# A change to a kernel

A Trainium2 kernel in raw Bass for eight cores. Each change is traced through the code before it is run; then its result is given, and at the end why.

## The inputs

The reference program's inputs, by name, type and shape, before any split over the cores:

~~~text
L0_attn_x: float32 [4, 512, 512]
L0_attn_Wqk_w: float32 [128, 512]
L0_attn_Wqk_b: float32 [128]
L0_attn_Wv_w: float32 [64, 512]
L0_attn_Wv_b: float32 [64]
L0_attn_Wo_w: float32 [512, 64]
L0_attn_Wo_b: float32 [512]
L0_ffn_base_W: float32 [512, 512]
L0_ffn_base_b: float32 [512]
L0_ffn_router_W: float32 [15, 512]
L0_ffn_router_b: float32 [15]
L0_ffn_A: float32 [8, 16, 512]
L0_ffn_B: float32 [8, 512, 16]
L0_ffn_expert_map: int32 [15]
L0_c: float32 [4, 512]
L0_wmod: float32 [512, 3072]
L1_attn_wq: float32 [512, 512]
L1_attn_wk: float32 [512, 128]
L1_attn_wv: float32 [512, 128]
L1_attn_wo: float32 [512, 512]
L1_ffn_W: float32 [512, 512]
L1_ffn_b: float32 [512]
L1_ffn_Wq: float32 [256, 512]
L1_ffn_Wk: float32 [256, 512]
L1_ffn_A: float32 [8, 16, 512]
L1_ffn_Bm: float32 [8, 512, 16]
L1_c: float32 [4, 512]
L1_wmod: float32 [512, 3072]
~~~

## The kernel

This version passes the check below. Parts that the changes do not touch are left out, as marked.

~~~python
import concourse.bass as bass
from concourse import mybir
from contextlib import ExitStack
F32 = mybir.dt.float32
F32R = mybir.dt.float32r
BF16 = mybir.dt.bfloat16
I32 = mybir.dt.int32
ALU = mybir.AluOpType
ACT = mybir.ActivationFunctionType
AX = mybir.AxisListType
CORES = 8
P = 128
D = 512
N = 512
TT = N // P
CH = D // P
OWN = P // 2
NQ = TT * OWN
UT = NQ // P
EPS = 1e-5
GATE_MIN = 0.25
NEG = -1e30
BIG = 3e38
# ... lines 24 to 30 stand in the diff
BLK = 32
STACK = 3 * BLK
JW = 4
HALF = P // 2
# ... lines 35 to 37 left out
PAD = VALS - HD0
# ... lines 39 to 46 left out
         [(2 * s + j, kt) for s in range(1, H0 // 2) for kt in range(TT) for j in range(2)]
# ... lines 48 to 61 stand in the diff
    def add(job, bank, reads=1):
        n, r = jobs.get(bank, 0), reads_done.get(bank, 0)
        table[job] = (bank, n, r, r + reads)
        jobs[bank], reads_done[bank] = n + 1, r + reads
    add("mod0.0", "A"), add("mod0.1", "T")
    for c, bank in enumerate(("X0", "X1", "X2", "K0")):
# ... lines 68 to 74 left out
    for _, what, *which in BETWEEN0:
        add(f"mx0.{which[0]}" if what == "mx" else f"{what}{which[0]}.{which[1]}", "T")
    add("pv0", "A", 2)
    for j, bank in enumerate(("K2", "K0")):
# ... lines 79 to 85 stand in the diff
        add(f"t1.{c}", bank)
    add("ar0.0", "X2", 2), add("ar0.1", "K2", 2)
# ... lines 88 to 94 stand in the diff
    add("sk1.0", "X0", 2), add("sq1.0.0", "X2"), add("sq1.0.1", "X1")
# ... lines 96 to 102 left out
        if what in ("mx", "sq"):
# ... lines 104 to 107 left out
        bank = ("A", "X2")[quad % 2]
# ... lines 109 to 112 left out
    for u, bank in enumerate(("X0", "X1")):
        add(f"nt1.3.{u}", bank, 2)
# ... lines 115 to 121 stand in the diff
    return table
def ahead0(unit):
# ... lines 124 to 126 left out
JOBS = job_table()
GATES = (2, 5)
# ... lines 129 to 131 left out
def build(nc, t):
    with ExitStack() as ctx:
        def sb(name, shape, dt=F32):
            return ctx.enter_context(nc.sbuf_tensor(name, shape, dt))
        def sem(name):
            return ctx.enter_context(nc.semaphore(name))
        x = sb("x", [P, TT, D])
        xq = sb("xq", [P, UT, D])
# ... lines 140 to 145 left out
        vals = sb("vals", [P, PAD + TT * KV * HALF])
# ... lines 147 to 153 stand in the diff
        wsum = sb("wsum", [P, 2, D])
        wqk0 = sb("wqk0", [P, CH, P])
# ... lines 156 to 161 left out
        wv1 = sb("wv1", [P, CH, P])
        wq1 = sb("wq1", [P, CH, D])
        wo1 = sb("wo1", [P, CH, D])
# ... lines 165 to 167 left out
        bv = sb("bv", [P, H0 * HD0])
        brout = sb("brout", [P, NMAP])
# ... lines 170 to 175 stand in the diff
        maskk_f = sb("maskk_f", [P, P])
        maskk = sb("maskk", [P, P], BF16)
# ... lines 178 to 184 stand in the diff
        c_in = sb("c_in", [P, 2 * CH])
        c_e = sb("c_e", [P, 2 * CH])
        silu = sb("silu", [P, 2 * CH])
        modc = sb("modc", [P, 2, 6, CH])
        gsign = sb("gsign", [P, D], BF16)
        gate = sb("gate", [P, 2, D])
# ... lines 191 to 214 left out
        qk_hi, qk_lo = hTR, hTL
# ... lines 216 to 221 stand in the diff
        ps = {k: ctx.enter_context(nc.psum_tensor(k, [P, 512], F32)) for k in BANKS}
# ... lines 223 to 231 stand in the diff
        s_rows = sem("max_rows_set")
# ... lines 233 to 238 stand in the diff
        s_bn, s_stats, s_var, s_rstd, s_xn = sem("bn"), sem("stats"), sem("vareps"), sem("rstd"), sem("xn")
        s_shift, s_xn_last = sem("norm_shift"), sem("xn_last")
        s_mhi, s_mlo = sem("max_high"), sem("max_low")
        s_pv = sem("values_done")
# ... lines 243 to 245 left out
        def bank(job):
            return ps[JOBS[job][0]]
        def free(eng, job):
            b, _, r, _ = JOBS[job]
            if r:
                eng.wait_ge(read[b], r)
        def filled(eng, job):
            b, n, _, _ = JOBS[job]
            eng.wait_ge(full[b], n + 1)
        def drained(eng, job, short=0):
            b, _, _, r = JOBS[job]
            eng.wait_ge(read[b], r - short)
        def fill(job):
            return full[JOBS[job][0]]
        def drain(job):
            return read[JOBS[job][0]]
# ... lines 262 to 276 left out
        def _(sp):
            def chunks(w):
                return w.rearrange("(c p) n -> p c n", p=P)
            def row_to_all(dst, v, s):
                sp.dma_start(dst, v.rearrange("(a n) -> a n", a=1).to_broadcast([P, v.shape[0]])).then_inc(s, 16)
# ... lines 282 to 293 stand in the diff
            sp.dma_start(consts[:, :], t["consts"]).then_inc(ld["consts"], 16)
            for q in range(TT):
                sp.dma_start(x[:, q, :], t["x"][q * P:(q + 1) * P, :]).then_inc(ld[f"x{q}"], 16)
            load_mod(0, 0)
# ... lines 298 to 318 stand in the diff
            sp.dma_start(wq1[:, :, :], chunks(t["wq1"])).then_inc(ld["kvq1"], 16)
            sp.dma_start(wv1[:, :, :], chunks(t["wv1"])).then_inc(ld["kvq1"], 16)
            wo_rows = t["wo1"].rearrange("(pr a half p) n -> pr p half a n", pr=2, a=2, half=2)
# ... lines 322 to 329 stand in the diff
            row_to_all(bias[:, :], t["b1"], ld["bias1"])
            filled(sp, "y1.3")
            sp.dma_start(wB[:, :], t["wB1"]).then_inc(ld["b1"], 16)
            for q in range(TT):
# ... lines 334 to 339 stand in the diff
            sp.dma_start(wA1[:, :, :], chunks(t["wA1"])).then_inc(ld["a1"], 16)
            for u in range(UT):
                parts = column_parts(u)
# ... lines 343 to 347 left out
        def _(gp):
# ... lines 349 to 355 left out
            gp.memset(ones[:, :], 1.0).then_inc(s_init, 1)
            gp.memset(pick[:, :, :].bitcast(F32), 0.0).then_inc(s_init, 1)
            gp.memset(mpad[:, :, :].bitcast(F32), 0.0).then_inc(s_init, 1)
            gp.memset(vals[:, :], 0.0).then_inc(s_init, 1)
# ... lines 360 to 365 stand in the diff
                gp.tensor_tensor(vareps[:, q:q + 1], mv[:, q, 1:2], epscol[:, :], ALU.add).then_inc(s_var, 1)
                gp.wait_ge(s_var, n + 1)
                gp.tensor_tensor(rstd[:, q:q + 1], vareps[:, q:q + 1], half[:, :], ALU.pow).then_inc(s_rstd, 1)
                if q == XN_TILES[p]:
# ... lines 370 to 387 stand in the diff
                gp.tensor_tensor(gbias[:, :], bias[:, :], gate[:, 1, :], ALU.mult).then_inc(s_bg, 1)
            def split(w, hi, lo, made, s_hi, s_lo):
                for c in range(CH):
                    gp.tensor_copy(hi[:, c, :], w[:, c, :]).then_inc(s_hi, 1)
                for c in range(CH):
                    gp.wait_ge(s_hi, made + c + 1)
                    gp.tensor_tensor(lo[:, c, :], w[:, c, :], hi[:, c, :].bitcast(F32), ALU.subtract).then_inc(s_lo, 1)
# ... lines 395 to 406 stand in the diff
            split(wbase, w_hi, w_lo, 0, s_whi, s_wlo)
# ... lines 408 to 417 left out
            gp.wait_ge(s_bg, 1)
            gp.wait_ge(s_xn, XN_AT[2])
            gp.wait_ge(s_xn_last, 1)
            for q in range(TT):
# ... lines 422 to 432 stand in the diff
            gp.wait_ge(s_wg, 2 * CH + 1)
            drained(gp, "y1.3")
            split(wbase, w_hi, w_lo, CH, s_whi, s_wlo)
            gp.wait_ge(ld["b1"], 16)
# ... lines 437 to 447 left out
            gp.wait_ge(s_bg, 2)
            for u in range(UT):
# ... lines 450 to 456 stand in the diff
            return modc[:, layer, kind, :], modc[:, layer, kind + 1, :]
        def scale_made(eng, p):
            for kind in (3 * (p % 2), 3 * (p % 2) + 1):
                drained(eng, f"mod{p // 2}.{kind}")
        @block.scalar
        def _(act):
            def modulation(layer, kind):
                job = f"mod{layer}.{kind}"
# ... lines 465 to 476 stand in the diff
                filled(act, f"t{p}.{c}")
                act.activation(hT[:, c, :], bank(f"t{p}.{c}")[:, :], ACT.Identity,
                               scale=scale[:, c:c + 1], bias=shift[:, c:c + 1]).then_inc(drain(f"t{p}.{c}"), 1)
# ... lines 480 to 492 left out
            def copy(dst, job, src):
                act.activation(dst, src, ACT.Copy).then_inc(drain(job), 1)
# ... lines 495 to 519 left out
            def maxima0(i):
# ... lines 521 to 524 left out
            for u in range(UNITS0):
                if u >= SLOTS:
# ... lines 527 to 537 stand in the diff
                copy(oT0[0:HALF, half], f"ob0.{j}", bank(f"ob0.{j}")[0:HALF, 0:N // 2])
            normalised(1, x)
            for c in (0, 2):
# ... lines 541 to 554 stand in the diff
                filled(act, f"q1.{i}")
                copy(qp_hi[:, 2 * i:2 * i + 2, :], f"q1.{i}", bank(f"q1.{i}")[:, :].rearrange("p (g n) -> p g n", g=2))
            def queries(g):
                if g % 2:
                    queries_high(g // 2)
            def key_stack1(layer, g):
                filled(act, f"sk1.{g}")
                key_stack(1, f"sk1.{g}", (2 * g, 2 * g + 1), head_rows1)
            def query_stack1(g, i):
# ... lines 564 to 575 left out
            def maxima1(g, pr):
# ... lines 577 to 579 left out
            def raw_sums(quad, parts=1):
                job, w = f"pv1.{quad}", N // parts
                filled(act, job)
# ... lines 583 to 589 stand in the diff
                     bank(job)[:, 0:blocks * P].rearrange("p (t a n) -> p t a n", t=blocks, a=2))
            maxima1(0, 0)
            for u in range(UNITS1):
# ... lines 593 to 600 left out
                filled(act, f"e1.{u}")
# ... lines 602 to 608 stand in the diff
# ... lines 609 to 612 left out
            def modulated3(c):
# ... lines 614 to 616 left out
# ... lines 617 to 626 stand in the diff
                filled(act, f"s{u}")
                copy(qs[:, u, :], f"s{u}", bank(f"s{u}")[:, 0:E * DK])
            act.wait_ge(s_lg, 2)
            act.activation(lg[:, 0:UT, 0:E], lg[:, 0:UT, 0:E], ACT.Exp, scale=float(DK) ** -0.5).then_inc(s_ex, 1)
# ... lines 631 to 633 left out
        def _(dve):
            steps = [0]
            def step(ins):
                ins.then_inc(s_step, 1)
                steps[0] += 1
                dve.wait_ge(s_step, steps[0])
# ... lines 640 to 666 left out
            def modulated(p, c, src, dst, job):
# ... lines 668 to 670 left out
                dve.tensor_scalar(dst, src, scale[:, c:c + 1], shift[:, c:c + 1], ALU.mult, ALU.add).then_inc(drain(job), 1)
            def maxima_split(n, buffer, m, heads, before):
                if before:
                    filled(dve, before)
# ... lines 675 to 701 stand in the diff
            dve.reciprocal(c_e[:, :], c_e[:, :]).then_inc(s_silu, 1)
            dve.wait_ge(s_silu, 2)
            dve.tensor_tensor(silu[:, :], c_in[:, :], c_e[:, :], ALU.mult).then_inc(s_silu, 1)
            dve.memset(fours[:, :], 4.0).then_inc(s_fours, 1)
            dve.memset(oT0[H0 * HD0:H0 * HD0 + 1, :], 1.0).then_inc(s_const, 1)
            dve.wait_ge(s_init, 8)
            for b in (0, 1, 4, 6):
# ... lines 709 to 715 stand in the diff
            filled(dve, "qk0")
            drained(dve, "qk0", 1)
            dve.scalar_tensor_tensor(out=part_lo, in0=bank("qk0")[:, :], scalar=bqk, in1=part_hi.bitcast(F32),
                                     op0=ALU.add, op1=ALU.subtract).then_inc(drain("qk0"), 1)
# ... lines 720 to 724 left out
            parts = [(layer, GATES[kind] if what == "gate" else kind, c)
                     for _, what, layer, kind in [job for job in BETWEEN0 if job[1] != "mx"] for c in range(CH)]
            for n in range(UNITS0):
# ... lines 728 to 730 left out
                dve.tensor_reduce(mcol[:, s % 2, k, qt:qt + 1], bank(job)[:, :], AX.X, ALU.max, negate=True)\
# ... lines 732 to 737 stand in the diff
                        .then_inc(drain("v0"), 1)
                if n == TT - 1 or n % (2 * TT) == 2 * TT - 1:
# ... lines 740 to 742 left out
                    if s == 0:
# ... lines 744 to 761 stand in the diff
                rec = srec[:, turn, 0:n].rearrange("p (b h) -> p b h", h=heads)
                filled(dve, job)
                dve.reciprocal(rec, src[:, :, heads:, 0]).then_inc(drain(job), 1)
                drained(dve, job, len(dsts))
                each = 2 * blocks // len(dsts)
                for i, dst in enumerate(dsts):
                    b = slice(i * each, (i + 1) * each)
                    dve.tensor_tensor(dst, src[:, b, 0:heads, :], rec[:, b, :, None].to_broadcast([P, each, heads, w]), ALU.mult)                        .then_inc(drain(job), 1)
            for j in range(2):
# ... lines 771 to 783 stand in the diff
                                  brout[:, None, :].to_broadcast([P, 2, NMAP]), ALU.add).then_inc(drain(f"ar0.{j}"), 1)
# ... lines 785 to 792 left out
            for q in range(TT):
                ins = dve.max(top[:, q, :], lg[:, q, 0:NMAP])
# ... lines 795 to 797 left out
            for q in range(TT):
                ins = dve.match_replace(out=rest[:, q, 0:NMAP], in_to_replace=top[:, q, :], in_values=lg[:, q, 0:NMAP],
# ... lines 800 to 805 stand in the diff
            for q in range(TT):
                ins = dve.scalar_tensor_tensor(out=hw[:, q, :].rearrange("p (e r) -> p e r", e=E),
                                               in0=ar[q // 2][:, q % 2, 0:E * R].rearrange("p (e r) -> p e r", e=E),
                                               scalar=lrec[:, q:q + 1], in1=wexp[:, q, :, None].to_broadcast([P, E, R]),
# ... lines 810 to 826 stand in the diff
                            bank("sq1.0.1")[0:STACK, :].rearrange("p (a t n) -> p t a n", a=2, t=TT)).then_inc(drain("sq1.0.1"), 1)
            def normalised1(quad, job, first, blocks):
                if quad == 2:
# ... lines 830 to 837 stand in the diff
# ... lines 838 to 850 left out
                if n % (nq // 2) == nq // 2 - 1:
                    drained(dve, f"x1.{n - 1}")
# ... lines 853 to 863 stand in the diff
            dve.wait_ge(ld["xq"], 32)
            norm(3, xq, [f"y2.{u}" for u in range(UT)])
# ... lines 866 to 889 left out
            for u in range(UT):
                dve.wait_ge(s_xb, TT + u + 1)
                filled(dve, f"y3.{u}")
                for part in column_parts(u):
                    dve.tensor_tensor(xq[:, u, part], xq[:, u, part], bank(f"y3.{u}")[:, part], ALU.add).then_inc(drain(f"y3.{u}"), 1)
        @block.tensor
        def _(pe):
# ... lines 897 to 911 stand in the diff
# ... lines 912 to 916 left out
            def keep_clock(job, products):
                free(pe, job)
                for _ in range(products):
                    pe.matmul(bank(job)[:, 0:P], ident[:, :], ident[:, :], start=True, stop=True)
# ... lines 921 to 928 stand in the diff
                        if q == 0:
                            free(pe, job)
# ... lines 931 to 936 stand in the diff
# ... lines 937 to 940 left out
            Q_HI, Q_LO, K_HI, K_LO = 0, 2, 4, 3
# ... lines 942 to 945 left out
            def key_stack(layer, s):
                job = f"sk{layer}.{s}"
                free(pe, job)
                first = H0 * HD0 if layer == 0 else 0
                stack(bank(job)[0:STACK, :], K_HI, K_LO, first + s * BLK, part_hi, part_lo).then_inc(fill(job), 1)
            def query_stack1(g, i):
# ... lines 952 to 983 left out
            def values0(p):
# ... lines 985 to 989 left out
                for j in range(2):
                    h = 2 * s + j
                    unit = ORDER0.index((h, kt))
                    drained(pe, f"e0.{unit}")
                    at = PAD + (kt * H0 + h) * HALF - s * HD0
                    mm = pe.matmul(bank("pv0")[j * HALF:(j + 1) * HALF, :], vals[:, at:at + HALF], slot(unit), start=(p == 0), stop=last)
                mm.then_inc(fill("pv0") if last else s_pv, 1)
            pe.wait_ge(s_init, 8)
# ... lines 998 to 1007 stand in the diff
                mm = pe.matmul(bank("qk0")[:, :], wqk0[:, c, :], hT[:, c, :], start=(c == 0), stop=(c == CH - 1))
            mm.then_inc(fill("qk0"), 1)
# ... lines 1010 to 1020 left out
            first = [("sq0.0", Q_HI, Q_LO, 0), ("sk0.0", K_HI, K_LO, H0 * HD0)]
# ... lines 1022 to 1049 left out
            for j in range(2):
# ... lines 1051 to 1057 stand in the diff
                free(pe, f"ob0.{j}")
# ... lines 1059 to 1075 left out
            def wide_low(dst, tokens, lo, wh, last):
                for c in range(CH):
# ... lines 1078 to 1084 stand in the diff
                if q % 2 == 0:
                    free(pe, job)
# ... lines 1087 to 1098 left out
            for q in range(TT):
                free(pe, f"y1.{q}")
                wide_high(bank(f"y1.{q}")[:, :], slice(q * P, (q + 1) * P), hTR, w_hi, w_lo)
# ... lines 1102 to 1109 stand in the diff
                    free(pe, "w1")
                    for at in range(TT):
                        mm = pe.transpose(bank("w1")[:, at * P:(at + 1) * P], hw[:, at, :], ident[:, :])
                    mm.then_inc(fill("w1"), 1)
                elif q == 2:
                    pe.wait_ge(s_wg, CH + 1)
                    drained(pe, "w1")
# ... lines 1117 to 1123 stand in the diff
            for c in range(CH):
# ... lines 1125 to 1177 left out
            def key_major1(n):
# ... lines 1179 to 1186 left out
                pe.matmul(dst[:, :, 0, :], identb[:, :], maskk[:, None, :].to_broadcast([P, n_pr, 2 * OWN]),
                          start=False, stop=True).then_inc(fill(job), 1)
            def values1(kh, kt):
                quad, j = kh // PER1, kh % PER1
# ... lines 1191 to 1197 stand in the diff
                    if block == kt:
                        drained(pe, f"e1.{kh * len(KM1) + n}")
                at = PAD + (kt * KV + kh) * HALF - j * HD1
# ... lines 1201 to 1205 left out
                if kt == TT - 1:
                    mm.then_inc(fill(job) if done else s_pv, 1)
            def raw_turned(job, short, raw_job, first, blocks):
# ... lines 1209 to 1215 stand in the diff
                for i in range(blocks):
                    mm = pe.transpose(bank(job)[:, i * P:(i + 1) * P], on[:, first + i, :], ident[:, :])
                mm.then_inc(fill(job), 1)
            for n in range(ahead1(-1)):
# ... lines 1220 to 1224 left out
                elif n in (4, 5):
# ... lines 1226 to 1232 stand in the diff
                    query_major1(n)
# ... lines 1234 to 1263 left out
                turned_back(f"ob1.1.{j}", j * TT // UT, TT // UT)
# ... lines 1265 to 1275 stand in the diff
                    if u == 0 and c < 2:
                        free(pe, job)
# ... lines 1278 to 1371 left out
~~~

## The check

Each version is built for the chip and then run in the instruction-level simulator with its race detector on. The run must end, and the outputs must be finite and agree with the reference within bounds. A version can fail by a data race, a semaphore race, a deadlock, NaN or inf, wrong values, a read of memory that it has not written, or a refusal by the build. The simulator fills memory that was never written with NaN and refuses most reads of bytes that still belong to an earlier tile.

## Change 1, to the kernel above

~~~diff
--- before.py
+++ after.py
@@ -24,7 +24,8 @@
 NMAP = 15
 E, R, DK = 8, 16, 32
 LORA_SCALE0 = 2.0
-RING = 2
+RING = 3
+CHUNKED = 2
 H0, HD0 = 8, 8
 KV, REP, HD1 = 8, 4, 16
 STEPS = 4
@@ -48,14 +49,18 @@
 PAIRS0 = [(s, kt) for s in range(H0 // 2) for kt in range(TT)]
 PAIR_AT = {ORDER0.index((2 * s + 1, kt)): p for p, (s, kt) in enumerate(PAIRS0)}
 LAG = 2
-BETWEEN0 = [(3, "mx", 1), (6, "mx", 2), (7, "gate", 0, 0), (11, "gate", 0, 1), (14, "mx", 3), (15, "mod", 0, 3),
-            (19, "mod", 0, 4), (22, "mx", 4), (23, "mod", 1, 0)]
+BETWEEN0 = [(3, "mx", 1), (6, "mx", 2), (7, "gate", 0, 0), (10, "gate", 0, 1), (14, "mx", 3), (15, "mod", 0, 3),
+            (19, "mod", 0, 4), (22, "mx", 4)]
+PART0 = 10
+GATE0 = {20: 0, 25: 1}
+GATE1 = {16: 0, 23: 1}
 NORM1 = {16: 0, 28: 1, 40: 2}
 RAW1 = {14: 0, 26: 1, 38: 2}
 BACK1 = 32
 UNITS1 = KV * len(KM1)
-BETWEEN1 = [(0, "q", 2), (1, "mx", 0, 1), (1, "q", 3), (4, "sk", 1, 2), (5, "sq", 2, 0), (6, "sq", 2, 1),
-            (8, "mx", 1, 0), (9, "sk", 1, 3), (10, "mx", 1, 1), (11, "sq", 3, 0), (12, "sq", 3, 1), (20, "mx", 2, 0), (22, "mx", 2, 1), (32, "mx", 3, 0), (34, "mx", 3, 1)]
+BETWEEN1 = [(0, "q", 2), (1, "mx", 0, 1), (1, "q", 3), (3, "gate", 1, 0), (4, "sk", 1, 2), (5, "sq", 2, 0), (6, "sq", 2, 1),
+            (7, "gate", 1, 1), (8, "mx", 1, 0), (9, "sk", 1, 3), (10, "mx", 1, 1), (11, "sq", 3, 0), (12, "sq", 3, 1), (20, "mx", 2, 0), (22, "mx", 2, 1), (32, "mx", 3, 0), (34, "mx", 3, 1),
+            (40, "mod", 1, 3), (45, "mod", 1, 4)]
 MOD_ORDER = [0, 1, 2, 5, 3, 4]
 def job_table():
     table, jobs, reads_done = {}, {}, {}
@@ -79,7 +84,7 @@
         add(f"nt0.{j}", bank, 3)
     for j, bank in enumerate(("X0", "K1")):
         add(f"ob0.{j}", bank)
-    add("mod1.1", "T"), add("gate1.0", "T")
+    add("mod1.0", "T"), add("mod1.1", "T")
     for q, bank in enumerate(("X1", "X2", "K2", "A")):
         add(f"y0.{q}", bank)
     for c, bank in enumerate(("X0", "K0", "K1", "X1")):
@@ -88,7 +93,6 @@
     for q, bank in enumerate(("A", "K1", "K0", "X0")):
         add(f"y1.{q}", bank)
     add("w1", "X1")
-    add("gate1.1", "T")
     for c, bank in enumerate(("X2", "K2", "X1", "A")):
         add(f"t2.{c}", bank)
     add("k1", "K1", 2), add("q1.0", "K0", 2), add("v1", "T")
@@ -115,7 +119,6 @@
     for u, bank in enumerate(("A", "K2")):
         add(f"ob1.1.{u}", bank)
     add("y2.0", "K0"), add("y2.1", "K1")
-    add("mod1.4", "T"), add("mod1.3", "T")
     add("t3.0", "K2", 2), add("t3.1", "A", 2)
     add("ar1", "X2"), add("s0", "T", 2), add("s1", "X0", 2)
     add("y3.0", "X1"), add("y3.1", "K0", 2), add("w3", "K1")
@@ -147,7 +150,6 @@
         strips = vals[:, PAD:].rearrange("p (t h w) -> p t h w", t=TT, h=KV)
         oT0 = sb("oT0", [H0 * HD0 + 1, N])
         oT1 = sb("oT1", [P, REP, NQ])
-        raw = sb("raw", [P, N])
         on = sb("on", [P, TT, P])
         srec = sb("srec", [P, 2, TT * 2 * PER1])
         wmod = sb("wmod", [P, RING, CH, D])
@@ -170,6 +172,7 @@
         emap = sb("emap", [P, NMAP], I32)
         emapf = sb("emapf", [P, NMAP])
         onehot = sb("onehot", [P, E, NMAP])
+        eids = sb("eids", [P, E])
         consts = sb("consts", [P, 9])
         head_rows0, head_rows1, max_rows, bqk = consts[:, 0:4], consts[:, 4:6], consts[:, 6:8], consts[:, 8:9]
         maskq = sb("maskq", [P, N])
@@ -178,7 +181,7 @@
         ident = sb("ident", [P, P])
         identb = sb("identb", [P, P], BF16)
         pick = sb("pick", [P, P // BLK, 7 * BLK], F32R)
-        ones = sb("ones", [P, P])
+        ones = sb("ones", [P, 1])
         fours = sb("fours", [P, P])
         epscol = sb("epscol", [P, 1])
         half = sb("half", [P, 1])
@@ -216,6 +219,7 @@
         QSf = QS[:, :, :, :, :].rearrange("p g r (u t) n -> p (g r u) (t n)", u=2)
         h3R, h3L = QSf[:, 0:CH, :], QSf[:, CH:2 * CH, :]
         wQK, wA1 = wq1, wk1
+        raw0, raw1 = [w[:, :, :].rearrange("p c n -> p (c n)") for w in (wqk0, wv1)]
         junk = [w[:, :, :].rearrange("p c n -> p (c n)") for w in (wqk0, war)]
         hw = oT1[:, 0:2, :].rearrange("p a (t n) -> p (a t) n", t=2)
         hwT = oT1[:, 2:4, :].rearrange("p a (t n) -> p (a t) n", t=2)
@@ -223,9 +227,9 @@
         full = {k: sem(f"full_{k}") for k in BANKS}
         read = {k: sem(f"read_{k}") for k in BANKS}
         ld = {k: sem(f"ld_{k}") for k in ("c", "x0", "x1", "x2", "x3", "consts", "qkv0", "wo0", "ffn0", "wbase",
-                                          "kvq1", "wo1", "w1", "wqk1", "a1", "b1", "bias1", "xq", "out")}
+                                          "kvq1", "wo1", "w1", "wqk1", "a1", "b1", "bias1", "xq", "out", "bv", "maps", "masks")}
         ld_mod = [sem(f"ld_mod{n}") for n in range(RING)]
-        ld_first = [[sem(f"ld_first{n}_{c}") for c in range(CH)] for n in range(RING)]
+        ld_first = [[sem(f"ld_first{n}_{c}") for c in range(CH)] for n in range(CHUNKED)]
         s_mstep, s_msum = sem("mod_step"), sem("mod_summed")
         s_init = sem("init")
         s_const = sem("const")
@@ -233,6 +237,7 @@
         s_silu_e, s_silu = sem("silu_e"), sem("silu")
         s_fours, s_gstep, s_gate = sem("fours_set"), sem("gate_step"), sem("gate_bounded")
         s_wog, s_wg, s_bg = sem("wo_gated"), sem("w_gated"), sem("bias_gated")
+        s_ident_bf, s_maskk, s_emap, s_onehot = sem("ident_bf16"), sem("maskk_bf16"), sem("map_cast"), sem("onehot")
         s_whi, s_wlo = sem("w_high"), sem("w_low")
         s_qkhi, s_qklo = sem("qk_high"), sem("qk_low")
         s_xb = sem("x_biased")
@@ -282,12 +287,15 @@
             def load_mod(layer, i):
                 n = 6 * layer + i
                 kind = MOD_ORDER[i]
-                if n < RING:
+                if n < CHUNKED:
                     for c in range(CH):
                         sp.dma_start(wmod[:, n, c, :], t["wmod0"][c * P:(c + 1) * P, kind * D:(kind + 1) * D])\
                             .then_inc(ld_first[n][c], 16)
                     return
-                sp.wait_ge(s_msum, n - RING + 1)
+                if n == RING:
+                    filled(sp, "mod0.0")
+                elif n > RING:
+                    sp.wait_ge(s_msum, n - RING)
                 sp.dma_start(wmod[:, n % RING, :, :], chunks(t[f"wmod{layer}"])[:, :, kind * D:(kind + 1) * D])\
                     .then_inc(ld_mod[n % RING], 16)
             sp.dma_start(c_in[:, :], t["c"]).then_inc(ld["c"], 16)
@@ -298,21 +306,21 @@
             load_mod(0, 1)
             sp.dma_start(wqk0[:, :, :], chunks(t["wqk0"])).then_inc(ld["qkv0"], 16)
             sp.dma_start(wv0[:, :, :], chunks(t["wv0"])).then_inc(ld["qkv0"], 16)
-            row_to_all(bv[:, :], t["bv0"], ld["qkv0"])
+            row_to_all(bv[:, :], t["bv0"], ld["bv"])
             load_mod(0, 2)
             sp.dma_start(wo0[:, :], t["wo0"]).then_inc(ld["wo0"], 16)
             load_mod(0, 3)
             sp.dma_start(wbase[:, :, :], chunks(t["wbase"])).then_inc(ld["wbase"], 16)
             load_mod(0, 4)
-            load_mod(0, 5)
             sp.dma_start(war[:, :, :], chunks(t["war"])).then_inc(ld["ffn0"], 16)
             sp.dma_start(wB[:, :], t["wB0"]).then_inc(ld["ffn0"], 16)
             row_to_all(bias[:, :], t["bbase"], ld["ffn0"])
             row_to_all(brout[:, :], t["brout"], ld["ffn0"])
-            row_to_all(emap[:, :], t["emap"], ld["ffn0"])
+            row_to_all(emap[:, :], t["emap"], ld["maps"])
             sp.wait_ge(s_init, 1)
-            sp.dma_start(maskq[:, N - P:N], t["maskq"]).then_inc(ld["consts"], 16)
-            sp.dma_start(maskk_f[:, :], t["maskk"]).then_inc(ld["consts"], 16)
+            sp.dma_start(maskq[:, N - P:N], t["maskq"]).then_inc(ld["masks"], 16)
+            sp.dma_start(maskk_f[:, :], t["maskk"]).then_inc(ld["masks"], 16)
+            load_mod(0, 5)
             for i in range(3):
                 load_mod(1, i)
             sp.dma_start(wk1[:, :, :], chunks(t["wk1"])).then_inc(ld["kvq1"], 16)
@@ -322,8 +330,8 @@
             for pr in range(2):
                 for half in range(2):
                     sp.dma_start(wo1[pr * HALF:(pr + 1) * HALF, 2 * half:2 * half + 2, :], wo_rows[pr, :, half]).then_inc(ld["wo1"], 16)
-            for i in range(3, 6):
-                load_mod(1, i)
+            load_mod(1, 3)
+            load_mod(1, 4)
             sp.wait_ge(s_wlo, CH)
             sp.dma_start(wbase[:, :, :], chunks(t["wW1"])).then_inc(ld["w1"], 16)
             sp.wait_ge(s_bg, 1)
@@ -334,6 +342,7 @@
                 drained(sp, f"y1.{q}")
             for odd in range(2):
                 sp.dma_start(xq[odd * OWN:(odd + 1) * OWN, :, :], x[0:OWN, odd::2, :]).then_inc(ld["xq"], 16)
+            load_mod(1, 5)
             filled(sp, "q1.1")
             sp.dma_start(wQK[:, :, :], chunks(t["wQK1"])).then_inc(ld["wqk1"], 16)
             filled(sp, "k1")
@@ -360,6 +369,8 @@
             gp.wait_ge(s_init, 9)
             gp.memset(strips[:, :, :, VALS:VALS + 1], float(H0 * HD0) ** 0.5).then_inc(s_init, 1)
             gp.memset(on[:, :, :], 0.0).then_inc(s_init, 1)
+            for e in range(E):
+                gp.memset(eids[:, e:e + 1], float(e)).then_inc(s_init, 1)
             def deviation(p, q):
                 n = LN_AT[p] + q
                 gp.wait_ge(s_stats, n + 1)
@@ -370,18 +381,6 @@
                     return
                 gp.wait_ge(s_rstd, n + 1)
                 gp.tensor_scalar(shifts[:, q:q + 1], mv[:, q, 0:1], rstd[:, q:q + 1], -1.0, ALU.mult, ALU.mult).then_inc(s_shift, 1)
-            def bounded_gate(layer, which):
-                job, n = f"gate{layer}.{which}", 2 * layer + which
-                g = gate[:, which, :]
-                drained(gp, job)
-                gp.tensor_scalar(gsign[:, :], g, 0.0, 0.5, ALU.is_ge, ALU.subtract).then_inc(s_gstep, 1)
-                gp.wait_ge(s_gstep, 3 * n + 1)
-                gp.tensor_tensor(g, g, gsign[:, :], ALU.mult).then_inc(s_gstep, 1)
-                gp.wait_ge(s_gstep, 3 * n + 2)
-                gp.tensor_scalar(g, g, 2 * GATE_MIN, None, ALU.max).then_inc(s_gstep, 1)
-                gp.wait_ge(s_gstep, 3 * n + 3)
-                gp.tensor_tensor(g, g, gsign[:, :], ALU.mult).then_inc(s_gate, 1)
-                gp.wait_ge(s_gate, n + 1)
             def gated(w, which, s):
                 gp.tensor_tensor(w, w, gate[0:w.shape[0], which, :], ALU.mult).then_inc(s, 1)
             def gated_bias():
@@ -395,12 +394,17 @@
             gp.wait_ge(s_init, 10)
             for q in range(TT):
                 deviation(0, q)
-            bounded_gate(0, 0)
+            gp.tensor_copy(identb[:, :], ident[:, :]).then_inc(s_ident_bf, 1)
+            gp.wait_ge(ld["maps"], 16)
+            gp.tensor_copy(emapf[:, :], emap[:, :]).then_inc(s_emap, 1)
+            gp.wait_ge(ld["masks"], 32)
+            gp.tensor_copy(maskk[:, :], maskk_f[:, :]).then_inc(s_maskk, 1)
+            gp.wait_ge(s_gate, 1)
             gp.wait_ge(ld["wo0"], 16)
             gated(wo0[:, :], 0, s_wog)
-            bounded_gate(0, 1)
+            gp.wait_ge(s_gate, 2)
             gp.wait_ge(ld["wbase"], 16)
-            gp.wait_ge(ld["ffn0"], 16 * 5)
+            gp.wait_ge(ld["ffn0"], 16 * 4)
             for c in range(CH):
                 gated(wbase[:, c, :], 1, s_wg)
             gp.wait_ge(s_wg, CH)
@@ -422,11 +426,11 @@
                 gp.tensor_tensor(x[:, q, :], x[:, q, :], gbias[:, :], ALU.add).then_inc(s_xb, 1)
             for q in range(TT):
                 deviation(2, q)
-            bounded_gate(1, 0)
-            bounded_gate(1, 1)
+            gp.wait_ge(s_gate, 3)
             gp.wait_ge(ld["wo1"], 16 * 4)
             for c in range(CH):
                 gated(wo1[:, c, :], 0, s_wog)
+            gp.wait_ge(s_gate, 4)
             gp.wait_ge(ld["w1"], 16)
             for c in range(CH):
                 gated(wbase[:, c, :], 1, s_wg)
@@ -450,7 +454,7 @@
                 gp.tensor_tensor(xq[:, u, :], xq[:, u, :], gbias[:, :], ALU.add).then_inc(s_xb, 1)
         def between(table, unit, modulation, gate_sum, maxima, queries=None, key_stack=None, query_stack=None):
             for at, what, *which in table:
-                if at == unit:
+                if at == unit and (what != "gate" or gate_sum):
                     {"mod": modulation, "gate": gate_sum, "mx": maxima, "q": queries, "sk": key_stack, "sq": query_stack}[what](*which)
         def modulated_scale(layer, p):
             kind = 3 * (p % 2)
@@ -465,12 +469,6 @@
                 filled(act, job)
                 act.activation(modc[:, layer, kind, :], bank(job)[:, 0:CH], ACT.Identity, bias=ones[:, 0:1] if kind % 3 else 0.0)\
                     .then_inc(drain(job), 1)
-            def gate_sum(layer, which):
-                job = f"gate{layer}.{which}"
-                filled(act, job)
-                if layer:
-                    act.wait_ge((s_wog, s_bg)[which], 1)
-                act.activation(gate[:, which, :], bank(job)[:, :], ACT.Copy).then_inc(drain(job), 1)
             def modulated(p, c):
                 shift, scale = modulated_scale(p // 2, p)
                 scale_made(act, p)
@@ -527,11 +525,11 @@
                     act.wait_ge(s_pv, freed0(u - SLOTS))
                 filled(act, f"e0.{u}")
                 act.activation(slot(u), bank(f"e0.{u}")[:, :], ACT.Exp).then_inc(drain(f"e0.{u}"), 1)
-                between(BETWEEN0, u, modulation, gate_sum, maxima0)
+                between(BETWEEN0, u, modulation, None, maxima0)
             filled(act, "pv0")
             for j in range(2):
                 half = slice(j * N // 2, (j + 1) * N // 2)
-                copy(raw[:, half], "pv0", bank("pv0")[:, half])
+                copy(raw0[:, half], "pv0", bank("pv0")[:, half])
             for j in range(2):
                 half = slice(j * N // 2, (j + 1) * N // 2)
                 filled(act, f"ob0.{j}")
@@ -541,14 +539,13 @@
                 modulated(1, c)
             act.wait_ge(s_lg, 1)
             act.activation(lg[:, :, 0:NMAP], lg[:, :, 0:NMAP], ACT.Exp).then_inc(s_ex, 1)
+            modulation(1, 0)
             modulation(1, 1)
             filled(act, "w1")
             copy(hwT[:, :, :].rearrange("p t n -> p (t n)"), "w1", bank("w1")[:, :])
-            gate_sum(1, 0)
             normalised(2, x)
             for c in (0, 2):
                 modulated(2, c)
-            gate_sum(1, 1)
             filled(act, "k1")
             copy(part_hi, "k1", bank("k1")[:, :])
             def queries_high(i):
@@ -583,7 +580,7 @@
                 if quad:
                     filled(act, f"nt1.{quad - 1}")
                 for i in range(parts):
-                    copy(raw[:, i * w:(i + 1) * w], job, bank(job)[:, i * w:(i + 1) * w])
+                    copy(raw1[:, i * w:(i + 1) * w], job, bank(job)[:, i * w:(i + 1) * w])
             def turned_back(half, job, first, blocks):
                 filled(act, job)
                 copy(oT1[:, 2 * half:2 * half + 2, first * OWN:(first + blocks) * OWN].rearrange("p a (t n) -> p t a n", t=blocks), job,
@@ -602,7 +599,7 @@
                 o, w = KOFF[kt] + pr * 2 * KW[kt], n_pr * 2 * KW[kt]
                 act.activation(PR[:, kh % 2, o:o + w], bank(f"e1.{u}")[:, 0:w], ACT.Exp, scale=HD1 ** -0.5)\
                     .then_inc(drain(f"e1.{u}"), 1)
-                between(BETWEEN1, u, modulation, gate_sum, maxima1, queries, key_stack1, query_stack1)
+                between(BETWEEN1, u, modulation, None, maxima1, queries, key_stack1, query_stack1)
                 if u in RAW1:
                     raw_sums(RAW1[u])
                 if u == BACK1 + 1:
@@ -617,10 +614,8 @@
                 filled(act, job)
                 act.activation(hT[:, c, 0:NQ], bank(job)[:, (c // 2) * NQ:(c // 2 + 1) * NQ], ACT.Identity,
                                scale=scale[:, c:c + 1], bias=shift[:, c:c + 1]).then_inc(drain(job), 1)
-            modulation(1, 4)
             act.wait_ge(ld["xq"], 32)
             normalised(3, xq)
-            modulation(1, 3)
             for c in (0, 2):
                 modulated3(c)
             for u in range(UT):
@@ -675,27 +670,41 @@
                 m = m.rearrange("p k j -> p j k")[:, :, heads]
                 v = mpad[:, buffer, STACK:STACK + TT * JW].rearrange("p (j i k) -> p j i k", i=2, k=2)
                 high, low = v[:, :, 0, heads], v[:, :, 1, heads]
-                dve.tensor_copy(high, m).then_inc(s_mhi, 1)
+                dve.tensor_tensor(high, m, m, ALU.max).then_inc(s_mhi, 1)
                 dve.wait_ge(s_mhi, n + 1)
                 dve.tensor_tensor(low, m, high.bitcast(F32), ALU.subtract).then_inc(s_mlo, 1)
             def mod_part(layer, kind, c):
                 n = 6 * layer + MOD_ORDER.index(kind)
-                if n < RING:
+                if n < CHUNKED:
                     dve.wait_ge(ld_first[n][c], 16)
                 elif c == 0:
-                    dve.wait_ge(ld_mod[n % RING], 16 * (n // RING))
+                    dve.wait_ge(ld_mod[n % RING], 16 * ((n - CHUNKED) // RING + 1))
                 w, f = wmod[:, n % RING, c, :], silu[:, layer * CH + c:layer * CH + c + 1]
                 if c == 0:
-                    if n >= 2:
+                    if n >= 3:
                         filled(dve, MOD_JOBS[n - 2])
                     dve.tensor_scalar(wsum[:, n % 2, :], w, f, None, ALU.mult).then_inc(s_mstep, 1)
                 else:
-                    dve.wait_ge(s_mstep, n * (CH - 1) + c)
+                    dve.wait_ge(s_mstep, (n - 1) * (CH - 1) + c)
                     dve.scalar_tensor_tensor(out=wsum[:, n % 2, :], in0=w, scalar=f, in1=wsum[:, n % 2, :], op0=ALU.mult,
                                              op1=ALU.add).then_inc(s_mstep if c < CH - 1 else s_msum, 1)
             def modulation(layer, kind):
                 for c in range(CH):
                     mod_part(layer, kind, c)
+            def bounded_gate(layer, which):
+                job, n = f"gate{layer}.{which}", 2 * layer + which
+                g = gate[:, which, :]
+                filled(dve, job)
+                if layer:
+                    dve.wait_ge((s_wog, s_bg)[which], 1)
+                if n:
+                    dve.wait_ge(s_gate, n)
+                dve.tensor_scalar(gsign[:, :], bank(job)[:, :], 0.0, 0.5, ALU.is_ge, ALU.subtract).then_inc(s_gstep, 1)
+                dve.wait_ge(s_gstep, n + 1)
+                dve.tensor_tensor(g, bank(job)[:, :], gsign[:, :], ALU.mult).then_inc(drain(job), 1)
+                drained(dve, job)
+                dve.scalar_tensor_tensor(out=g, in0=g, scalar=2 * GATE_MIN, in1=gsign[:, :], op0=ALU.max, op1=ALU.mult)\
+                    .then_inc(s_gate, 1)
             dve.wait_ge(s_silu_e, 1)
             dve.tensor_scalar(c_e[:, :], c_e[:, :], 1.0, None, ALU.add).then_inc(s_silu, 1)
             dve.wait_ge(s_silu, 1)
@@ -709,7 +718,6 @@
                 dve.tensor_copy(pick[:, :, b * BLK:(b + 1) * BLK], ident[:, :].rearrange("p (a n) -> p a n", n=BLK))\
                     .then_inc(s_const, 1)
             norm(0, x, None)
-            modulation(0, 0)
             modulation(0, 1)
             for c in (1, 3):
                 modulated(0, c, bank(f"t0.{c}")[:, :], hT[:, c, :], f"t0.{c}")
@@ -732,6 +740,7 @@
                     .then_inc(drain(job), 1)
                 if n == TT:
                     filled(dve, "v0")
+                    dve.wait_ge(ld["bv"], 16)
                     dve.wait_ge(s_init, 10)
                     dve.tensor_tensor(strips[:, :, :, 0:HD0], bank("v0")[:, 0:TT * H0 * HD0].rearrange("p (t h d) -> p t h d", t=TT, h=H0),
                                       bv[:, None, :].rearrange("p a (h d) -> p a h d", h=H0).to_broadcast([P, TT, H0, HD0]), ALU.add)\
@@ -744,18 +753,20 @@
                         maxima_split(k, 0, m, slice(k, k + 1), "mx0.0" if k else None)
                     else:
                         maxima_split(s + 1, s % 2, m, slice(0, 2), f"mx0.{s - 1}" if s >= 2 else None)
-                if n >= 12:
+                if n >= PART0 and parts:
                     mod_part(*parts.pop(0))
+                if n in GATE0:
+                    bounded_gate(0, GATE0[n])
             for part in parts:
                 mod_part(*part)
-            dve.wait_ge(ld["consts"], 16 * 3)
-            dve.tensor_copy(identb[:, :], ident[:, :]).then_inc(s_const, 1)
-            dve.tensor_copy(maskk[:, :], maskk_f[:, :]).then_inc(s_const, 1)
-            dve.wait_ge(ld["ffn0"], 16 * 5)
-            step(dve.tensor_copy(emapf[:, :], emap[:, :]))
-            for e in range(E):
-                ins = dve.tensor_scalar(onehot[:, e, :], emapf[:, :], float(e), LORA_SCALE0, ALU.is_equal, ALU.mult)
-            step(ins)
+            dve.wait_ge(s_emap, 1)
+            dve.wait_ge(s_init, 19)
+            dve.tensor_tensor(onehot[:, :, :], emapf[:, None, :].to_broadcast([P, E, NMAP]),
+                              eids[:, :, None].to_broadcast([P, E, NMAP]), ALU.is_equal).then_inc(s_onehot, 1)
+            dve.wait_ge(s_onehot, 1)
+            dve.tensor_tensor(onehot[:, :, :], onehot[:, :, :], onehot[:, :, :], ALU.add).then_inc(s_onehot, 1)
+            modulation(1, 0)
+            modulation(1, 1)
             def normalise(job, blocks, heads, dsts, turn):
                 n, w = 2 * blocks * heads, VALS // heads
                 src = bank(job)[:, 0:blocks * P].rearrange("p (b h d) -> p b h d", b=2 * blocks, d=w)
@@ -771,13 +782,13 @@
                 normalise(f"nt0.{j}", TT // 2, H0 // 2,
                           [on[:, 2 * j, i * HALF:(i + 1) * HALF].rearrange("p (s r d) -> p r s d", r=2, d=HD0) for i in range(2)], j)
             norm(1, x, [f"y0.{q}" for q in range(TT)])
-            modulation(1, 1)
             for c in (1, 3):
                 modulated(1, c, bank(f"t1.{c}")[:, :], hT[:, c, :], f"t1.{c}")
             for c in range(CH):
                 drained(dve, f"t1.{c}")
                 dve.tensor_copy(hTR[:, c, :], hT[:, c, :]).then_inc(s_hhi, 1)
             ar = [bank(f"ar0.{j}")[:, 0:2 * (E * R + NMAP)].rearrange("p (j n) -> p j n", j=2) for j in range(2)]
+            dve.wait_ge(ld["ffn0"], 16 * 4)
             for j in range(2):
                 filled(dve, f"ar0.{j}")
                 dve.tensor_tensor(lg[:, 2 * j:2 * j + 2, 0:NMAP], ar[j][:, :, E * R:],
@@ -800,6 +811,7 @@
                                         imm_value=0.0)
             step(ins)
             step(dve.tensor_tensor(sel[:, :, 0:NMAP], lg[:, :, 0:NMAP], rest[:, :, 0:NMAP], ALU.subtract))
+            dve.wait_ge(s_onehot, 2)
             step(dve.tensor_tensor(wsel[:, :, :, :], sel[:, :, None, 0:NMAP].to_broadcast([P, TT, E, NMAP]),
                                    onehot[:, None, :, :].to_broadcast([P, TT, E, NMAP]), ALU.mult))
             step(dve.tensor_reduce(wexp[:, :, :], wsel[:, :, :, :], AX.X, ALU.add))
@@ -810,17 +822,17 @@
                                                op0=ALU.mult, op1=ALU.mult)
                 if q % 2:
                     ins.then_inc(drain(f"ar0.{q // 2}"), 1)
-            modulation(1, 2)
-            modulation(1, 5)
             norm(2, x, [f"y1.{q}" for q in range(TT)])
             for c in (1, 3):
                 modulated(2, c, bank(f"t2.{c}")[:, :], hT[:, c, :], f"t2.{c}")
+            modulation(1, 2)
             def low_part(job, lo, hi):
                 filled(dve, job)
                 drained(dve, job, 1)
                 src = bank(job)[:, :] if job == "k1" else bank(job)[:, :].rearrange("p (g n) -> p g n", g=2)
                 dve.tensor_tensor(lo, src, hi.bitcast(F32), ALU.subtract).then_inc(drain(job), 1)
             low_part("k1", part_lo, part_hi)
+            modulation(1, 5)
             low_part("q1.0", qp_lo[:, 0:2, :], qp_hi[:, 0:2, :])
             filled(dve, "sq1.0.1")
             dve.tensor_copy(QS[0:STACK, 0, 1, :, :].rearrange("p t (a n) -> p t a n", a=2),
@@ -830,8 +842,8 @@
                     filled(dve, "ob1.0")
                 dst = on[:, first:first + blocks, :].rearrange("p t (r q h d) -> p (t r) q h d", r=2, q=2, d=HD1)
                 normalise(job, blocks, PER1, [dst[:, :, quad % 2]], (quad + first // 2) % 2)
-            parts = [(1, kind, c) for kind in (3, 4) for c in range(CH)]
             nq = len(QM1)
+            dve.wait_ge(ld["masks"], 32)
             for n in range(STEPS * nq):
                 g, (k, pr, ts) = n // nq, QM1[n % nq]
                 job = f"x1.{n}"
@@ -853,11 +865,13 @@
                     drained(dve, f"x1.{n}")
                     maxima_split(STEPS + 1 + 2 * g + pr, pr, mcol[:, g % 2, :, pr * TT:(pr + 1) * TT], slice(0, 2),
                                  f"mx1.{g - 1}.{pr}" if g else f"mx0.{STEPS - 1 + pr}")
-                if n >= 20 and parts:
-                    mod_part(*parts.pop(0))
+                if n in GATE1:
+                    bounded_gate(1, GATE1[n])
                 if n == 40:
                     normalised1(0, "nt1.0", 0, TT)
+            modulation(1, 3)
             normalised1(1, "nt1.1", 0, TT)
+            modulation(1, 4)
             normalised1(2, "nt1.2", 0, TT)
             for j in range(UT):
                 normalised1(3, f"nt1.3.{j}", j * TT // UT, TT // UT)
@@ -897,15 +911,27 @@
             def modulation(layer, kind):
                 job = f"mod{layer}.{kind}"
                 n = MOD_JOBS.index(job)
-                pe.wait_ge(s_msum, n + 1)
+                pe.wait_ge(s_msum, n)
                 free(pe, job)
                 for m in range(CH):
                     mm = pe.matmul(bank(job)[:, m:m + 1], wsum[:, n % 2, m * P:(m + 1) * P], ones[:, 0:1], start=True, stop=True)
                 mm.then_inc(fill(job), 1)
+            def direct(c):
+                job = "mod0.0"
+                if c == 0:
+                    pe.wait_ge(s_silu, 3)
+                    free(pe, job)
+                    pe.matmul(bank(job)[:, 0:CH], ident[:, :], maskq[:, 0:CH], start=True, stop=False)
+                pe.wait_ge(ld_first[0][c], 16)
+                for m in range(CH):
+                    mm = pe.matmul(bank(job)[:, m:m + 1], wmod[:, 0, c, m * P:(m + 1) * P], silu[:, c:c + 1],
+                                   start=False, stop=(c == CH - 1 and m == CH - 1))
+                if c == CH - 1:
+                    mm.then_inc(fill(job), 1)
             def gate_sum(layer, which):
                 job = f"gate{layer}.{which}"
                 n = MOD_JOBS.index(job)
-                pe.wait_ge(s_msum, n + 1)
+                pe.wait_ge(s_msum, n)
                 free(pe, job)
                 pe.matmul(bank(job)[:, :], fours[:, :], wsum[:, n % 2, :], start=True, stop=True).then_inc(fill(job), 1)
             IDLE = {0: ("v0", (0, 1, 1, 0)), 1: ("ar0.0", (3, 2, 2, 0)), 2: ("k1", (0, 0, 0, 3))}
@@ -921,8 +947,6 @@
             def turned(p):
                 for q in range(TT):
                     keep_clock(IDLE[p][0], IDLE[p][1][q])
-                    if p == 2 and q == 2:
-                        gate_sum(1, 1)
                     tile_normalised(p, q)
                     for c in range(CH):
                         job = f"t{p}.{c}"
@@ -931,6 +955,8 @@
                         mm = pe.transpose(bank(job)[:, q * P:(q + 1) * P], xn[:, q, c * P:(c + 1) * P], ident[:, :])
                         if q == TT - 1:
                             mm.then_inc(fill(job), 1)
+                    if p == 0 and q < TT - 1:
+                        direct(q)
             def stack_high(cols, at_hi, rows, hi):
                 pe.matmul(cols, pick[:, rows // BLK, at_hi * BLK:at_hi * BLK + STACK], hi, start=True, stop=False)
             def stack_low(cols, at_lo, rows, lo):
@@ -998,10 +1024,11 @@
             pe.wait_ge(s_fours, 1)
             keep_clock("v0", 12)
             turned(0)
-            modulation(0, 0)
+            direct(TT - 1)
+            keep_clock("v0", 4)
             modulation(0, 1)
-            keep_clock("v0", 5)
-            pe.wait_ge(ld["qkv0"], 16 * 3)
+            keep_clock("v0", 12)
+            pe.wait_ge(ld["qkv0"], 16 * 2)
             free(pe, "qk0")
             for c in range(CH):
                 drained(pe, f"t0.{c}")
@@ -1051,7 +1078,7 @@
                 drained(pe, "pv0", 1 - j)
                 free(pe, f"nt0.{j}")
                 for q in range(2):
-                    mm = pe.transpose(bank(f"nt0.{j}")[:, q * P:(q + 1) * P], raw[:, (2 * j + q) * P:(2 * j + q + 1) * P], ident[:, :])
+                    mm = pe.transpose(bank(f"nt0.{j}")[:, q * P:(q + 1) * P], raw0[:, (2 * j + q) * P:(2 * j + q + 1) * P], ident[:, :])
                 mm.then_inc(fill(f"nt0.{j}"), 1)
             for j in range(2):
                 drained(pe, f"nt0.{j}")
@@ -1078,7 +1105,7 @@
                     mm = pe.matmul(dst, lo[:, c, tokens], wh[:, c, :], start=False, stop=(last and c == CH - 1))
                 return mm
             turned(1)
-            pe.wait_ge(ld["ffn0"], 16 * 5)
+            pe.wait_ge(ld["ffn0"], 16 * 4)
             w = E * R + NMAP
             for q in range(TT):
                 job = f"ar0.{q // 2}"
@@ -1102,8 +1129,8 @@
                 if q == 0:
                     pe.wait_ge(s_hlo, CH)
                 wide_low(bank(f"y1.{q}")[:, :], slice(q * P, (q + 1) * P), hTL, w_hi, False)
-                if q == 0:
-                    modulation(1, 1)
+                if q < 2:
+                    modulation(1, q)
                 if q == 1:
                     for j in range(2):
                         drained(pe, f"ar0.{j}")
@@ -1117,7 +1144,6 @@
                     for at in range(3):
                         low_rank0(at)
             low_rank0(TT - 1)
-            gate_sum(1, 0)
             turned(2)
             pe.wait_ge(ld["kvq1"], 16 * 3)
             free(pe, "k1")
@@ -1191,7 +1217,7 @@
                 job = f"pv1.{quad}"
                 if kh == 0 and kt == 0:
                     drained(pe, "v1")
-                    pe.wait_ge(s_init, 12)
+                    pe.wait_ge(s_init, 20)
                 if j == 0 and kt == 0:
                     free(pe, job)
                 for n, (block, _, _) in enumerate(KM1):
@@ -1209,7 +1235,7 @@
                 drained(pe, raw_job, short)
                 free(pe, job)
                 for i in range(blocks):
-                    mm = pe.transpose(bank(job)[:, i * P:(i + 1) * P], raw[:, (first + i) * P:(first + i + 1) * P], ident[:, :])
+                    mm = pe.transpose(bank(job)[:, i * P:(i + 1) * P], raw1[:, (first + i) * P:(first + i + 1) * P], ident[:, :])
                 mm.then_inc(fill(job), 1)
             def turned_back(job, first, blocks):
                 free(pe, job)
@@ -1226,7 +1252,8 @@
                     query_stack1(1, n - 4)
                 if n == 7:
                     maxima_turned1(0, 0)
-            pe.wait_ge(s_const, 7)
+            pe.wait_ge(s_ident_bf, 1)
+            pe.wait_ge(s_maskk, 1)
             for u in range(UNITS1):
                 key_major1(u)
                 for n in range(ahead1(u - 1), ahead1(u)):
@@ -1265,11 +1292,8 @@
             for u in range(UT):
                 drained(pe, f"ob1.1.{u}")
                 projected(u, 1)
-            modulation(1, 4)
-            keep_clock("ar1", 2)
-            modulation(1, 3)
             for u in range(UT):
-                keep_clock("ar1", (2, 4)[u])
+                keep_clock("ar1", (8, 4)[u])
                 tile_normalised(3, u)
                 for c in range(CH):
                     job = f"t3.{c % 2}"
~~~

### Trace

1. Hunks in diff order.
   - Constants: RING 3, CHUNKED 2, `GATE0`, `GATE1`, PART0. `gate` 0.1 moves to unit 10. Gates and mods 1.3/1.4 move into BETWEEN1.
   - Job table: `mod1.0`, `mod1.1` on T before y0; late gate and mod adds removed.
   - Buffers: `raw` removed, `eids` added, `ones` [P,1]; `raw0` and `raw1` alias `wqk0` and `wv1`.
   - Semaphores: ld bv/maps/masks, `s_ident_bf`, `s_maskk`, `s_emap`, `s_onehot`.
   - SP: `load_mod` guards and order.
   - GpSimd: `bounded_gate` leaves; identb, emapf and maskk copies arrive.
   - ScalarE: `gate_sum` leaves, mods reordered.
   - VectorE: `bounded_gate` on PSUM, onehot in two ops, mod order.
   - TensorE: `direct` computes mod0.0; waits shift by one.

2. Ring slots. n=0 and n=1 are chunked; n=2 takes free slot 2. n=3 reuses slot 0 behind `filled(sp, "mod0.0")`, after the last direct matmul. n=4 waits `s_msum` ≥ 1 (slot 1, user n=1) and n=11 waits ≥ 8 (slot 2, user n=8). Index 0 no longer increments `s_msum`, so after index k it holds k.

3. Load waits, `16 * ((n - CHUNKED) // RING + 1)`: n=2, 3, 4 give 16; n=5, 6, 7 give 32; n=8, 9, 10 give 48; n=11 gives 64. Those are the first to third loads on each slot's `ld_mod` semaphore, and for n=11 the fourth on slot 2's. Each next load of a slot is issued only after VectorE consumed the previous one, so two never share a semaphore in flight.

4. `s_mstep`: n=1, c=1 waits 1; n=2, c=1 waits 4; n=11, c=3 waits 33. Each index adds 3, so all are exact. `wsum` parity: n=2 is the first user of slot 0; n=3 waits `filled(MOD_JOBS[1])`, n=11 waits gate1.1. VectorE's order is 0.1, the sixteen parts (kinds 2, 5, 3, 4), 1.0, 1.1, 1.2, 1.5, 1.3, 1.4, which is MOD_ORDER.

5. `direct`. Is it the same sum? lhsT is `wmod[:, 0, c, m*P:...]` and rhs is silu column c, giving sum over p of w·silu, four chunks deep; the old form summed chunks first. The group opens with ident times `maskq[:, 0:CH]`, start=True, writing four columns. The Trainium skill's PSUM page says a first matmul clears bits over the whole bank on its quadrants, and later ones add where bits are set. Nothing else may start in bank A meanwhile. Transposes go to X0, X1, X2, K0. `keep_clock("v0", 12)` stood before mod0.0 was ever read in the passing version, so v0 on A would have waited for ever there; v0 is elsewhere.

6. Is `maskq[:, 0:4]` zero and written? Its memset is in a left-out line. SP waits `s_init` ≥ 1 before loading only `N-P:N`, which fits a zero fill of the rest, and TensorE holds at `s_init` ≥ 8. The load touches other columns. The fill value is not printed.

7. `bounded_gate`. gsign is ±0.5; g = bank·gsign is 2|v| since `fours` gives 4v; then max with 0.5 times gsign gives ±max(|v|, 0.25), as before. `s_gstep` waits n+1. `drained` covers the write of g before the in-place op. `s_gate` ≥ n covers gsign reuse. One PSUM tensor input per instruction, legal. Writing layer 1's gate waits `s_wog` or `s_bg`, the waits taken off ScalarE.

8. Can bank T now deadlock in layer 0? Order on T: mx0.2 (unit 6), gate0.0 (7), gate0.1 (10), mx0.3 (14). `free(pe, "gate0.1")` needs VectorE's drain at n=20, so x0.20 must be issued by unit 10. mx0.3 needs the drain at n=25, so x0.25 by unit 14. The body of `ahead0` is left out. The passing code needed n=15 by unit 6 and n=23 by unit 14, which only bounds the lead from below at about 10; the new demand is about 12.

9. From the other side: index 5 starts at n=22 and waits gate0.1 (unit 10); formerly n=24 waited unit 11. Gate0.0's read at n=20 precedes n=22, and index 4 at n=18 waits gate0.0 at unit 7. No cycle appears in the printed order, provided the lead is about 12. The moves 11→10 and 24→22 fit that; the lead itself cannot be settled here.

10. Layer 1. The n==40 branch implies nq = 12. Gate1.0 is filled at unit 3 and drained at n=16; gate1.1 at unit 7, drained at n=23; mx1.1.0 at unit 8 follows. mx1.1.1 already needed n=23 by unit 10, and stacks for step 2 sit at units 5 and 6, so n near 24 is issued about there. `ahead1` is also left out. Mod 1.3 at unit 40 needs `s_msum` 10, made after the loop and before nt1.1; mod 1.4 at 45 needs 11, after nt1.1 filled at 28.

11. Table entries for gate1.*, mod1.3, mod1.4 must come from the BETWEEN1 loop; the branch beyond `if what in ("mx", "sq")` is left out. `between` already took modulation and gate callbacks there, which suggests general handling.

12. Aliases. `raw0` is written after pv0 is filled, long after qk0 read `wqk0`, on the same in-order TensorE stream. `raw1` is written after pv1.0, later than v1's use of `wv1`. `junk` also names `wqk0`; its use is not printed.

13. Other counts. ffn0 has war, wB, bias, brout: 64. qkv0 has two: 32, with bv awaited by `dve.wait_ge(ld["bv"], 16)`. masks has two: 32, awaited on GpSimd and VectorE. Eight eids memsets lift TensorE's `s_init` wait from 12 to 20; VectorE's 19 is 11 + 8. onehot doubled equals LORA_SCALE0 = 2.0, ordered by `s_onehot`. identb reads ident after `s_init` ≥ 10.

14. TensorE `modulation(1, q)` for q<2: mod1.1 needs ScalarE's read of mod1.0, which follows the Exp on `lg`; that needs ar0, already issued. SP's `load_mod(1, 5)` needs `s_msum` 8, made on VectorE after t2 and dependent on no later SP load. Space: wmod grows 8 KiB, raw and ones give back about 2.5 KiB; the total cannot be formed.

15. Weighing: every printed count closes. The riskiest new access is VectorE's in-place gate over bank T, closed by `drained(dve, job)` and `free`. The open points are the lead in `ahead0`, where too small a lead would deadlock, and the left-out table branch. The forecast is a pass, with deadlock as the main alternative.

Verdict before the run: it passes the check (chance of passing: 70 in 100).

### Result

The version passed the check. It also gave the right result on a Trainium2 chip.

## Why change 1 passed

A near version deadlocked:

~~~text
DeadlockException: Deadlock detected!
simulate(): machine quiescent with 21 timeline(s) still parked — deadlock:
  core 0 I-1672: parked on SemWait { wait: SyncWait { sync_type: semaphore, id: 114, ant_name: Some("read_T"), wait_mode: sem_ge_imm, wait_value: Some(7), wait_reg: None }, receive_overhead_ns: 29 }
  core 0 I-184: parked on SemWait { wait: SyncWait { sync_type: semaphore, id: 158, ant_name: Some("gate_bounded"), wait_mode: sem_ge_imm, wait_value: Some(1), wait_reg: None }, receive_overhead_ns: 8 }
[cut]
~~~

From that version to this one:

~~~diff
--- before.py
+++ after.py
@@ -50,8 +50,8 @@
 PAIR_AT = {ORDER0.index((2 * s + 1, kt)): p for p, (s, kt) in enumerate(PAIRS0)}
 LAG = 2
-BETWEEN0 = [(3, "mx", 1), (6, "mx", 2), (7, "gate", 0, 0), (11, "gate", 0, 1), (14, "mx", 3), (15, "mod", 0, 3),
+BETWEEN0 = [(3, "mx", 1), (6, "mx", 2), (7, "gate", 0, 0), (10, "gate", 0, 1), (14, "mx", 3), (15, "mod", 0, 3),
             (19, "mod", 0, 4), (22, "mx", 4)]
-PART0 = 8
-GATE0 = {21: 0, 25: 1}
+PART0 = 10
+GATE0 = {20: 0, 25: 1}
 GATE1 = {16: 0, 23: 1}
 NORM1 = {16: 0, 28: 1, 40: 2}
~~~

The easiest place to break is bank T between the two layer-0 gates. VectorE now drains gate0.0 itself, in `bounded_gate(0, GATE0[n])`, on the same in-order queue as `mod_part`. Index 5's first part waits `filled(dve, MOD_JOBS[n - 2])`, which is gate0.1. TensorE can fill gate0.1 only after `free(pe, job)` sees gate0.0's read of T.

Here `PART0 = 10` puts index 5's first part at step 10 + 12 = 22, and `GATE0 = {20: 0, 25: 1}` drains gate0.0 at step 20, so the drain precedes the wait.

In the near version `PART0 = 8` put that part at 8 + 12 = 20, while `GATE0 = {21: 0, 25: 1}` drained gate0.0 at 21. VectorE waited for gate0.1 and TensorE for a drain VectorE had not reached. The message fits: the park on `read_T` ≥ 7 matches `free` for gate0.1, the T job after gate0.0, though the left-out table lines keep the 7 from being recounted. The park on `gate_bounded` ≥ 1 is GpSimd's `gp.wait_ge(s_gate, 1)`: gate0.0 was never bounded. VectorE's own park is cut.

The rule, a drain before any wait that depends on it on one in-order queue, comes from the code; the Trainium skill states VectorE's strict FIFO.

The trace in hindsight. The forecast was right. Step 9 decided it: "Gate0.0's read at n=20 precedes n=22". 

Recounted: index 4 starts at 10 + 8 = 18 and index 5 at 22, against 24 in the old kernel. Step 8's demand also holds: step 25 by unit 14 means 26 steps issued, a lead of 12.

Steps 8 and 9 left the lead of `ahead0` open, step 11 the table branch for gates and mods, and step 6 the fill of `maskq`. The pass settles these for this version. Step 10's nq = 12 is a guess: the `n == 40` branch and the halving allow any even count of at least 12. Step 14's space sum rested on left-out lines, and the build settled it.

To carry over. When a bank's drain moves onto the in-order engine that also waits for that bank's next job, number both in that engine's loop and check that the drain's step comes before the wait's step, counting the order of statements within one step.
